# A change to a kernel

A Trainium2 kernel in Tile. Each change is traced through the code before it is run; then its result is given, and at the end why.

## The inputs

From the reference program:

~~~python
kernel_name = 'mk_conv_preact_d4_conv_nchw256_9f6c7f'
~~~

The reference program's inputs, by name, type and shape:

~~~text
x: float32 [4, 256, 64, 64]
L0_conv_conv_w: float32 [256, 256]
L0_conv_bn1_g: float32 [256]
L0_conv_bn1_b: float32 [256]
L0_conv_bn1_m: float32 [256]
L0_conv_bn1_v: float32 [256]
L0_conv_dw_w: float32 [256, 1, 3, 3]
L0_conv_dw_b: float32 [256]
L0_conv_dwbn_g: float32 [256]
L0_conv_dwbn_b: float32 [256]
L0_conv_dwbn_m: float32 [256]
L0_conv_dwbn_v: float32 [256]
L0_conv_off_w: float32 [72, 256]
L0_conv_off_b: float32 [72]
L0_conv_mask_w: float32 [36, 256]
L0_conv_mask_b: float32 [36]
L0_conv_inproj_w: float32 [256, 256]
L0_conv_inproj_b: float32 [256]
L0_conv_outproj_w: float32 [256, 256]
L0_conv_outproj_b: float32 [256]
L0_conv_bn2_g: float32 [256]
L0_conv_bn2_b: float32 [256]
L0_conv_bn2_m: float32 [256]
L0_conv_bn2_v: float32 [256]
L0_conv_se_down_w: float32 [64, 256]
L0_conv_se_down_b: float32 [64]
L0_conv_se_up_w: float32 [256, 64]
L0_conv_se_up_b: float32 [256]
L0_conv_fc1_w: float32 [1024, 256]
L0_conv_fc1_b: float32 [1024]
L0_conv_fc2_w: float32 [256, 1024]
L0_conv_fc2_b: float32 [256]
L1_conv_qkv_w: float32 [768, 256, 1, 1]
L1_conv_qkv_bn_scale: float32 [768]
L1_conv_qkv_bn_bias: float32 [768]
L1_conv_agg_dw_w: float32 [768, 1, 5, 5]
L1_conv_agg_dw_b: float32 [768]
L1_conv_agg_pw_w: float32 [768, 1, 1, 1]
L1_conv_agg_pw_b: float32 [768]
L1_conv_proj_w: float32 [256, 512, 1, 1]
L1_conv_proj_bn_scale: float32 [256]
L1_conv_proj_bn_bias: float32 [256]
L2_conv_weights: float32 [589824, 1]
L3_conv_theta_w: float32 [128, 256]
L3_conv_theta_b: float32 [128]
L3_conv_phi_w: float32 [128, 256]
L3_conv_phi_b: float32 [128]
L3_conv_g_w: float32 [128, 256]
L3_conv_g_b: float32 [128]
L3_conv_wz_w: float32 [256, 128]
L3_conv_wz_b: float32 [256]
~~~

## The kernel

This version passes the check below. Parts that the changes do not touch are left out, as marked.

~~~python
from contextlib import ExitStack
from functools import partial
from itertools import cycle
import concourse.bass as bass
import concourse.tile as tile
from concourse import mybir
from concourse.masks import make_identity
F32 = mybir.dt.float32
I32 = mybir.dt.int32
AF = mybir.ActivationFunctionType
ALU = mybir.AluOpType
AX = mybir.AxisListType
PSUM = bass.MemoryType.PSUM
DRAM = bass.MemoryType.DRAM
P = 128
N, C, H, W = 4, 256, 64, 64
HW = H * W
KT = C // P
NB = HW // 512
NT = HW // P
G, PT = 4, 9
Q = G * PT
CT = 8
NCH = NT // CT
RP, WR, UR, BR = 14, 4, 2, 16
RS, BP = RP * PT, RP * BR
BLOCKS = [(p0, min(BP, HW - p0)) for p0 in range(0, HW, BP)]
OB = 16
TY, TX = H + 2, W + 3
LEADS = 12, 14, 16, 18
SLOPE = 0.01
CONVOLVE, OFFSETS, BINARY = NB * 9 + 26, 60, 62
FEED = NB * 40 + 8
LINEAR, LAST = 930, 620
STEPS = 900
CONV, SECOND = NB * 22.5 + 11, 555
EPS_BN = 1e-5
EPS_GN = 1e-5
EPS_ATT = 1e-5
VEC = {}
_at = 0
for _name, _n in (
    ("bn_g", 6), ("bn_v", 6), ("bn_b", 6), ("bn_m", 6), ("dw_b", 2), ("outproj_b", 2),
    ("fc1_b", 8), ("fc2_b", 2), ("se_down_b", 1), ("se_up_b", 2),
    ("qkv_s", 6), ("qkv_b", 6), ("agg_dw_b", 6), ("agg_pw_w", 6), ("agg_pw_b", 6),
    ("proj_s", 2), ("proj_b", 2), ("theta_b", 1), ("phi_b", 1), ("wz_b", 2),
    ("dw3", 18), ("dw5", 150),
):
    VEC[_name] = (_at, _n)
    _at += _n
NVEC = _at
ROWS = {"inproj_b": (0, C), "offmask_b": (C, 3 * Q), "g_b": (C + 3 * Q, P)}
NROWS = C + 3 * Q + P
CON = {"bd": (0, P), "oh": (P, 16), "bx": (P + 16, Q), "by": (P + 16 + Q, CT * Q),
       "gi": (P + 16 + Q + CT * Q, Q), "sel": (P + 16 + 2 * Q + CT * Q, 4 * P),
       "own": (P + 16 + 2 * Q + CT * Q + 4 * P, OB)}
NCON = P + 16 + 2 * Q + CT * Q + 4 * P + OB
class Net:
    def __init__(self, ctx, tc, a, out):
        self.tc, self.nc, self.a, self.out, self.kept = tc, tc.nc, a, out, []
        e = ctx.enter_context
        self.cp = e(tc.tile_pool(name="const", bufs=1, side="left"))
        self.ps1 = e(tc.tile_pool(name="ps1", bufs=1, space=PSUM))
        self.mm = e(tc.tile_pool(name="mm", bufs=3, space=PSUM))
        self.banks, self.alone = cycle(["mm"]), False
        self.dp = e(tc.tile_pool(name="scratch", bufs=1, space=DRAM))
    def ps(self, name="ps"):
        tag = next(self.banks)
        return (self.mm if tag == "mm" else self.ps1).tile([P, 512], F32, name=name, tag=tag)
    def long(self):
        return self.ps1.tile([P, 512], F32, name="ps", tag=next(self.idle)) if self.alone else self.ps()
    def rsqrt(self, pool, v, eps, cols, name):
        nc = self.nc
        ve = pool.tile([P, cols], F32, name=name + "_ve")
        nc.vector.tensor_scalar(ve, v, eps, None, ALU.add)
        r = pool.tile([P, cols], F32, name=name + "_r")
        nc.scalar.activation(r, ve, AF.Sqrt)
        nc.vector.reciprocal(r, r)
        t = pool.tile([P, cols], F32, name=name + "_t")
# ... lines 80 to 82 left out
        nc.vector.tensor_tensor(r, r, t, ALU.mult)
        return r
    def stats(self, st, x, b):
        for k in range(KT):
            self.nc.vector.bn_stats(st[:, k, b, :], x[:, k])
    def groupnorm(self, pool, st, name):
        nc = self.nc
        mv = pool.tile([P, KT, 2], F32, name=name + "_mv")
# ... lines 91 to 95 left out
        mg = pool.tile([P, KT], F32, name=name + "_mg")
        nc.vector.tensor_copy(mg, pg[:, 0:KT])
        d = pool.tile([P, KT], F32, name=name + "_d")
# ... lines 99 to 105 left out
        bi = pool.tile([P, KT], F32, name=name + "_bi")
        nc.vector.scalar_tensor_tensor(bi, mg, -1.0, sc, ALU.mult, ALU.mult)
        yield 4
        return sc, bi
    def folded(self, pool, out, w, sc, bi, name):
        nc = self.nc
        n = w.shape[2] // P
        ps = self.ps(name + "_pb")
        for m in range(n):
            for k in range(KT):
                nc.tensor.matmul(ps[:, m:m + 1], w[:, k, m * P:(m + 1) * P], bi[:, k:k + 1], start=k == 0, stop=k == KT - 1)
        add = pool.tile([P, n], F32, name=name + "_add")
        nc.vector.tensor_copy(add, ps[:, 0:n])
        for k in range(KT):
            nc.scalar.activation(out[:, k], w[:, k], AF.Identity, scale=sc[:, k:k + 1])
        return add
    def block(self, pool, src, b, name, **more):
        t = pool.tile([P, KT, 512], F32, name=name, **more)
        self.nc.sync.dma_start(t, src[:, :, b * 512:(b + 1) * 512])
        return t
    def vec(self, name, i=0, n=1):
        at = VEC[name][0] + i
        return self.v[:, at:at + n]
    def con(self, name):
        at, n = CON[name]
        return self.cn[:, at:at + n]
    def row(self, name):
        at, n = ROWS[name]
        return self.rows[:, at:at + n]
    def depthwise(self, acc, src, w, k, rows, cols, r0, bias=None, step=lambda cost: cost, out=None):
        nc = self.nc
        for t in range(k * k):
            s = src[:, r0 + t // k:r0 + t // k + rows, t % k:t % k + cols]
            wt = w[:, t:t + 1]
            if t:
                to = acc if out is None or t < k * k - 1 else out
                nc.vector.scalar_tensor_tensor(to, s, wt, acc, ALU.mult, ALU.add)
            elif bias is not None:
                nc.vector.tensor_scalar(acc, s, wt, bias, ALU.mult, ALU.add)
            else:
                nc.vector.tensor_scalar(acc, s, wt, None, ALU.mult)
            if self.alone or t % 3 == 2 or t == k * k - 1:
                yield step(1.3 if self.alone else 3.9)
    def products(self, pool, acc, src, w, k, rows, cols, r0, bias, step):
        nc = self.nc
        for t in range(k * k):
            s = src[:, r0 + t // k:r0 + t // k + rows, t % k:t % k + cols]
            if t:
                m = pool.tile([P, rows, cols], F32, name="m", tag="product", bufs=3)
                nc.scalar.activation(m, s, AF.Copy, scale=w[:, t:t + 1])
                nc.gpsimd.tensor_tensor(acc, acc, m, ALU.add)
            else:
                nc.scalar.activation(acc, s, AF.Identity, bias=bias, scale=w[:, t:t + 1])
            yield step(0.5)
    def setup(self):
        nc, cp, a = self.nc, self.cp, self.a
        self.v = cp.tile([P, NVEC], F32, name="vec")
        nc.sync.dma_start(self.v, a["vec"])
        self.cn = cp.tile([P, NCON], F32, name="con")
        nc.sync.dma_start(self.cn, a["con"])
        self.rows = cp.tile([P, NROWS], F32, name="rows")
        nc.sync.dma_start(self.rows, a["rows"])
        self.ow = cp.tile([P, G, C], F32, name="ow")
        nc.sync.dma_start(self.ow, a["outproj_wT"])
        self.ident = cp.tile([P, P], F32, name="ident")
        make_identity(nc, self.ident)
        self.ones = cp.tile([P, P], F32, name="ones")
        nc.vector.memset(self.ones, 1.0)
        self.bd8 = cp.tile([P, P], F32, name="bd8")
# ... lines 175 to 177 left out
        sh = cp.tile([P, 6], F32, name="bn_sh")
# ... lines 179 to 188 left out
        self.low1 = cp.tile([P, 8], F32, name="low1")
        nc.vector.tensor_scalar(self.low1, self.vec("fc1_b", n=8), SLOPE, None, ALU.mult)
        self.b5 = cp.tile([P, 6], F32, name="b5")
        nc.vector.tensor_tensor(self.b5, self.vec("agg_dw_b", n=6), self.vec("agg_pw_w", n=6), ALU.mult)
        nc.vector.tensor_tensor(self.b5, self.b5, self.vec("agg_pw_b", n=6), ALU.add)
        self.zero = cp.tile([P, TX * 2], F32, name="zero")
        nc.vector.memset(self.zero, 0.0)
        dt = self.dp.tile
        im = range(N)
        self.tab = [dt([G, TY, TX, 2, 64], F32, name=f"tab{n}") for n in im]
# ... lines 199 to 205 left out
    def binarise(self):
        nc = self.nc
        parts = [(k, slice(t, t + 3)) for k in range(KT) for t in range(0, 9, 3)]
        with self.tc.tile_pool(name="bin", bufs=1, side="left") as sp, \
                self.tc.tile_pool(name="bin2", bufs=2, side="left") as bp:
            def real(part):
                k, t = part
                w = bp.tile([P, 3, C], F32, name="w")
                nc.sync.dma_start(w, self.a["w2T"][:, k, t])
                return w
            sums = sp.tile([P, 6, C], F32, name="sums")
            for i, part in enumerate(parts):
                w = real(part)
                yield 1
                t = bp.tile([P, 3, C], F32, name="t")
                nc.vector.scalar_tensor_tensor(t, w, -1.0, w, ALU.mult, ALU.max)
                nc.vector.tensor_reduce(sums[:, i], t.rearrange("p t o -> p o t"), AX.X, ALU.add)
                yield 2
# ... lines 224 to 226 left out
            scale = sp.tile([P, C], F32, name="scale")
            nc.scalar.activation(scale, ps[:, 0:C], AF.Copy, scale=1.0 / (C * 9))
            yield 2
            for part in parts:
                w = real(part)
                yield 1
                t = bp.tile([P, 3, C], F32, name="t")
                s = bp.tile([P, 3, C], F32, name="s")
# ... lines 235 to 237 left out
                yield 3
                nc.vector.tensor_scalar(t, w, -1.0, 1.0, ALU.max, ALU.min)
                nc.vector.tensor_tensor(s, s, t, ALU.subtract)
                nc.vector.tensor_tensor(s, s, t, ALU.add)
                yield 2
                u = bp.tile([P, 4, C], F32, name="u")
                nc.scalar.copy(u[:, 0], s[:, 0])
                nc.scalar.activation(u[:, 1], s[:, 2], AF.Copy, scale=-1.0)
                nc.scalar.activation(t[:, 0], s[:, 1], AF.Copy, scale=0.5)
# ... lines 247 to 251 left out
    def weights(self, pool):
        nc = self.nc
        w = {}
        for key, name, n in (("cw", "conv_wT", C), ("iw", "inproj_wT", C), ("mw", "offmask_wT", 3 * Q)):
            w[key] = pool.tile([P, KT, n], F32, name=key)
            nc.sync.dma_start(w[key], self.a[name])
        ps = self.ps()
        for m in range(KT):
            dg = pool.tile([P, P], F32, name=f"dg{m}")
            nc.vector.tensor_scalar(dg, self.ident, self.inv[:, m:m + 1], None, ALU.mult)
            nc.tensor.matmul(ps[:, m * P:(m + 1) * P], self.ones, dg, start=True, stop=True)
        for k in range(KT):
            nc.vector.tensor_tensor(w["cw"][:, k], w["cw"][:, k], ps[:, 0:C], ALU.mult)
        return w
    def convolve(self, n, w, sp, bp, pads, used):
        nc, a = self.nc, self.a
        src = a["x"][n].rearrange("(k p) s -> p k s", p=P)
        st = sp.tile([P, KT, NB, 6], F32, name="st")
# ... lines 270 to 272 left out
        for b in range(NB):
            xs.append(self.block(bp, src, b, "x", bufs=NB))
            self.stats(st, xs[b], b)
            yield 1.5
        sc, bi = yield from self.groupnorm(sp, st, "g0")
        cw = sp.tile([P, KT, C], F32, name="cwf")
        sh = self.folded(sp, cw, w["cw"], sc, bi, "g0")
        nc.vector.tensor_tensor(sh, sh, self.sh[:, 0:KT], ALU.add)
        low = sp.tile([P, KT], F32, name="low")
# ... lines 282 to 294 left out
        rw = lambda v: v.rearrange("p (r w) -> p r w", w=W)
        later, now = {}, 0
        def after(lag, f, *args):
            later.setdefault(now + lag, []).append(partial(f, *args))
        def write(to, v):
            if n:
                nc.sync.dma_start(to, v)
            else:
                self.kept.append((to, v))
        def convolved(b, x, yb, m):
            ps = self.ps1.tile([P, 512], F32, name="cv", tag="vk")
            for k in range(KT):
                nc.tensor.matmul(ps, cw[:, k, m * P:(m + 1) * P], x[:, k], start=k == 0, stop=k == KT - 1)
            t = bp.tile([P, 512], F32, name="lk")
            after(1, lambda: nc.scalar.activation(t, ps, AF.Identity, bias=low[:, m:m + 1], scale=SLOPE))
            after(1, lambda: nc.vector.scalar_tensor_tensor(yb[:, m], ps, sh[:, m:m + 1], t, ALU.add, ALU.max))
            after(2, spread, b, yb, m)
        def spread(b, yb, m):
            self.spread({c: p[:, m] for c, p in own.items()}, rw(yb[:, m]), b, 1)
            if m:
                write(self.y_d[n][:, :, b * 512:(b + 1) * 512], yb)
                c, h = divmod(b, 2)
                for ready in [c - 1] * (b > 0 and not h) + [c] * (b == NB - 1):
                    pads.append((n, ready, own.pop(ready)))
        def projected(b, x, yb, xo, j2):
            ps = self.ps().rearrange("p (r o) -> p r o", o=C)
            for r in range(2):
                for h in range(2):
                    at = (4 * h + 2 * j2 + r) * W
                    for k in range(KT):
                        nc.tensor.matmul(ps[64 * h:64 * h + 64, r], yb[:, k, at:at + W], w["iw"][:, k], start=k == 0, stop=k == KT - 1)
            after(1, added, b, x, yb, xo, j2, ps)
        def added(b, x, yb, xo, j2, ps):
# ... lines 328 to 331 left out
            if not j2:
                return
            for h in range(2):
                v = xo[64 * h:64 * h + 64]
# ... lines 336 to 342 left out
        def steps():
            last = None
            for b in range(NB + 1):
                if b < NB:
                    x = xs[b]
                    yb = bp.tile([P, KT, 512], F32, name="yc", bufs=3)
                for m in range(KT):
                    if b < NB:
                        if not m and (not b or b % 2 and b // 2 + 1 < NCH):
                            need[now + 1] = (b + 1) // 2
                        convolved(b, x, yb, m)
                    yield 2
                    if last:
                        if not m:
                            xo = bp.tile([P, G, 4, 64], F32, name="xo")
# ... lines 358 to 361 left out
        for cost in steps():
            yield cost
            now += 1
            if now in need:
                while len(own) + len(pads) - len(used) > 2:
                    yield 0
                own[need[now]] = new(need[now])
            for f in later.pop(now, ()):
                f()
    def shifts(self, first, last, mw, bp, pads, used):
        for i in range(first, last):
            while i >= len(pads):
                yield 0
            yield from self.offsets(*pads[i], mw, bp, used)
    def padded(self, pool, k, rows, pad, c, name="pad", **more):
        t = pool.tile([P, k, rows, W + 2 * pad], F32, name=name, **more)
        edges = [t[:, :, :, 0:pad], t[:, :, :, W + pad:]]
        edges += [t[:, :, 0:pad, pad:W + pad]] * (c == 0) + [t[:, :, rows - pad:, pad:W + pad]] * (c == NCH - 1)
        for v in edges:
            self.nc.vector.memset(v, 0.0)
        return t
    def spread(self, pads, v, b, pad, first=None):
        nc = self.nc
        c, h = divmod(b, 2)
        own = pads[c][:, pad + 8 * h:pad + 8 * h + 8, pad:W + pad]
        if first:
            first(own)
        else:
            nc.scalar.copy(own, v)
        if h and c + 1 < NCH:
            nc.scalar.copy(pads[c + 1][:, 0:pad, pad:W + pad], (own if first else v)[:, 8 - pad:8])
        if c and not h:
            nc.scalar.copy(pads[c - 1][:, 16 + pad:, pad:W + pad], (own if first else v)[:, 0:pad])
    def offsets(self, n, c, y, mw, bp, used):
        nc = self.nc
        t = bp.tile([P, KT, 1024], F32, name="t", bufs=1)
        for k in range(KT):
            acc = self.ps1.tile([P, 16, W], F32, name="agg", tag="agg")
            yield from self.depthwise(acc, y[:, k], self.w3[:, k], 3, 16, W, 0, bias=self.sh[:, 2 + k:3 + k])
            yield 2
            nc.scalar.activation(t[:, k], acc.rearrange("p r w -> p (r w)"), AF.Identity, scale=SLOPE)
            yield 2
            nc.vector.tensor_tensor(t[:, k], acc.rearrange("p r w -> p (r w)"), t[:, k], ALU.max)
            yield 3
        used.append(c)
        off = bp.tile([P, CT, 2 * Q], F32, name="off")
        ml = bp.tile([P, CT, Q], F32, name="ml")
        for h in range(2):
            ps = self.ps().rearrange("p (j o) -> p j o", o=P)
            for j in range(4):
                at = (4 * h + j) * P
                for k in range(KT):
                    nc.tensor.matmul(ps[:, j, 0:3 * Q], t[:, k, at:at + P], mw[:, k], start=k == 0, stop=k == KT - 1)
            ob = self.row("offmask_b").unsqueeze(1).to_broadcast([P, 4, 3 * Q])
            nc.vector.tensor_tensor(off[:, 4 * h:4 * h + 4], ps[:, :, 0:2 * Q], ob[:, :, 0:2 * Q], ALU.add)
# ... lines 417 to 419 left out
    def coordinates(self, bp, n, c, off, ml):
        nc = self.nc
        M = CT * Q
        loc = bp.tile([P, 2, M], F32, name="loc")
# ... lines 424 to 427 left out
        nc.vector.scalar_tensor_tensor(tq(loc[:, 1]), o4[:, :, :, 1], float(2 * CT * c), tq(self.con("by")), ALU.add, ALU.add)
        nc.vector.tensor_scalar(loc, loc, -1.0, float(W), ALU.max, ALU.min)
        li = bp.tile([P, 2, M], I32, name="li")
        nc.vector.tensor_copy(li, loc)
        f0 = bp.tile([P, 2, M], F32, name="f0")
        nc.vector.tensor_copy(f0, li)
        gt = bp.tile([P, 2, M], F32, name="gt")
# ... lines 435 to 439 left out
        t1 = bp.tile([P, M], F32, name="t1")
        nc.vector.scalar_tensor_tensor(t1, f0[:, 1], float(TX), f0[:, 0], ALU.mult, ALU.add)
        sd = bp.tile([P, CT, PT, G * 5], F32, name="sd")
# ... lines 443 to 448 left out
        mx = bp.tile([P, CT * G], F32, name="mx")
        bc = lambda v: v.unsqueeze(2).to_broadcast([P, CT * G, PT])
        nc.vector.tensor_reduce(mx, mg, AX.X, ALU.max)
        nc.vector.tensor_tensor(mg, mg, bc(mx), ALU.subtract)
        nc.scalar.activation(mg, mg, AF.Exp)
        yield 3
        nc.vector.tensor_reduce(mx, mg, AX.X, ALU.add)
        nc.vector.reciprocal(mx, mx)
        nc.vector.tensor_tensor(mg, mg, bc(mx), ALU.mult)
        yield 3
        mf = ml.rearrange("p t q -> p (t q)")
        wt = sd[:, :, :, G:].rearrange("p t q (g a b) -> p t g q a b", g=G, a=2)
        for xt, wx in ((0, w0[:, 0]), (1, loc[:, 0])):
            ax = bp.tile([P, M], F32, name="ax")
            nc.vector.tensor_tensor(ax, wx, mf, ALU.mult)
            for yt, wy in ((0, w0[:, 1]), (1, loc[:, 1])):
                nc.vector.tensor_tensor(wt[:, :, :, :, xt, yt], gq(ax), gq(wy), ALU.mult)
        nc.sync.dma_start(
            self.s_d[n][0:HW * PT].rearrange("(t p q) f -> p t (q f)", p=P, q=PT)[:, c * CT:(c + 1) * CT, :],
            sd.rearrange("p t q f -> p t (q f)"))
        yield 4
    def sample(self, n, ssum):
        nc, sp = self.nc, self.sp
        table = self.tab[n].rearrange("g y x s c -> (g y x) (s c)")
        blocks, images, at, dp, dT, po, later = {}, {}, {}, {}, {}, {}, {}
        def halves(name):
            t = self.ps1.tile([P, 2, 256], F32, name=name, tag=name)
            return cycle([t[:, 0], t[:, 1]])
        accs, dps = halves("acc"), halves("dp")
        def load(b):
            p0, np_ = BLOCKS[b]
            whole, part = np_ // RP, np_ % RP
            nr = whole + (part > 0)
            sl = sp.tile([P, BR, G * 5], F32, name="sl")
            rows = self.s_d[n][p0 * PT:p0 * PT + nr * RS, :].rearrange("(r p) f -> p r f", p=RS)
            more = self.s_d[n][p0 * PT + RS:p0 * PT + (nr + 1) * RS, :].rearrange("(r p) f -> p r f", p=RS)
            nc.sync.dma_start(sl[0:RS, 0:nr], rows)
            nc.sync.dma_start(sl[RS:P, 0:nr], more[0:P - RS])
            rounds = [(r, RP) for r in range(whole)] + [(whole, part)] * (part > 0)
            blocks[b] = sl, rounds
        def weigh(b, r):
            sl, rounds = blocks[b]
            nu = min(WR, len(rounds) - r)
            wm = self.gp.tile([P, WR, 4 * G, OB], F32, name="wm")
            sh = [P, nu, 4 * G, OB]
            nc.vector.tensor_tensor(
                wm[:, 0:nu], self.con("own").unsqueeze(1).unsqueeze(1).to_broadcast(sh),
                sl[:, r:r + nu, G:].unsqueeze(3).to_broadcast(sh), ALU.mult)
            return wm
        def gathered(sl, wm, acc, r):
            r4, acc = r % WR, acc[:, r % UR * P:(r % UR + 1) * P]
            g = self.gp.tile([P, G, 256], F32, name="g", bufs=7)
            for i in range(G):
                nc.gpsimd.indirect_dma_start(
                    out=g[:, i, :], out_offset=None, in_=table,
                    in_offset=bass.IndirectOffsetOnAxis(ap=sl.bitcast(I32)[:, r, i:i + 1], axis=0))
            for x in range(2):
                for i in range(G):
                    nc.tensor.matmul(acc[32 * i:32 * i + 32, :], wm[:, r4, 4 * i + 2 * x:4 * i + 2 * x + 2, :],
                                     g[:, i, x * P:(x + 1) * P], start=x == 0, stop=x == 1)
        def moved(acc, nu, u):
            at[u] = sp.tile([P, UR, P], F32, name="at")
            nc.scalar.copy(at[u].rearrange("p v c -> p (v c)")[:, 0:nu * P], acc[:, 0:nu * P])
        def turned(nu, u):
            dp[u] = next(dps).rearrange("p (v g s o) -> p v g s o", v=UR, g=G, s=2)
            for v in range(nu):
                nc.tensor.transpose(dp[u][:, v].rearrange("p g s o -> p (g s o)"), at[u][:, v], self.ident)
        def spread(unit, b, u):
            if b not in dT:
                p0, np_ = BLOCKS[b]
                dT[b] = sp.tile([P, G, BP], F32, name="dT", bufs=1)
                images[b] = sp.tile([P, KT, BP], F32, name="yb")
                nc.sync.dma_start(images[b][:, :, 0:np_], self.y_d[n][:, :, p0:p0 + np_])
            full = sum(1 for _, m in unit if m == RP)
            for v0, v1, m in ((0, full, RP), (full, len(unit), unit[-1][1])):
                for s in range(2):
                    if v0 < v1:
                        hs = slice(64 * s, 64 * s + 64)
                        q0 = RP * (unit[0][0] + v0)
                        nc.scalar.copy(
                            dT[b][hs, :, q0:q0 + m * (v1 - v0)].rearrange("p g (v o) -> p g v o", o=m),
                            dp[u][hs, v0:v1, :, s, 0:m].rearrange("p v g o -> p g v o"))
        def project(b, m):
            np_ = BLOCKS[b][1]
            po[m] = self.ps("po")
            for k in range(G):
                nc.tensor.matmul(po[m][:, 0:np_], self.ow[:, k, m * P:(m + 1) * P], dT[b][:, k, 0:np_], start=k == 0, stop=k == G - 1)
        def add(b, m):
            ym = images[b][:, m, 0:BLOCKS[b][1]]
            nc.vector.tensor_tensor(ym, po[m][:, 0:BLOCKS[b][1]], ym, ALU.add)
        def finish(b, m):
            p0, np_ = BLOCKS[b]
            ym = images[b][:, m, 0:np_]
            nc.scalar.activation(ym, ym, AF.Identity, bias=self.sh[:, 4 + m:5 + m],
                                 scale=self.inv[:, 4 + m:5 + m], accum_out=ssum[:, m, b:b + 1])
            if m == KT - 1:
                nc.sync.dma_start(self.x2_d[n][:, :, p0:p0 + np_], images[b][:, :, 0:np_])
        load(0)
        order = [(b, r) for b, (_, np_) in enumerate(BLOCKS) for r in range(-(-np_ // RP))]
        wm = weigh(0, 0)
        for i, (b, r) in enumerate(order):
            for f in later.pop(i, ()):
                f()
            sl, rounds = blocks[b]
            if r % UR == 0:
                acc = next(accs)
            gathered(sl, wm, acc, r)
            if r == 0 and b + 1 < len(BLOCKS):
                load(b + 1)
            ends = r + 1 == len(rounds)
            if r % WR == 0:
                if r + WR < len(rounds):
                    nxt = weigh(b, r + WR)
                elif b + 1 < len(BLOCKS):
                    nxt = weigh(b + 1, 0)
            if r % UR == UR - 1 or ends:
                unit = rounds[r - r % UR:r + 1]
                todo = [partial(moved, acc, len(unit), i), partial(turned, len(unit), i), partial(spread, unit, b, i)]
                todo = [(i + 1 + j + (j == 2 and r < UR), f) for j, f in enumerate(todo)]
                if ends:
                    todo += [(i + 4 + m + j, partial(f, b, m)) for m in range(KT) for j, f in enumerate((project, add, finish))]
                for j, f in todo:
                    later.setdefault(j, []).append(f)
            if r % WR == WR - 1 or ends:
                wm = nxt
            yield 1
        for i in sorted(later):
            for f in later[i]:
                f()
    def feedforward(self, n, ssum, st):
        nc, tc, a = self.nc, self.tc, self.a
        with tc.tile_pool(name=f"fa{n}", bufs=1, side="right") as sp, \
                tc.tile_pool(name=f"fb{n}", bufs=2, side="right") as bp:
            f1 = sp.tile([P, KT, 4 * C], F32, name="f1")
            nc.sync.dma_start(f1, a["fc1_wT"])
            f2 = sp.tile([P, 4 * KT, C], F32, name="f2")
            nc.sync.dma_start(f2, a["fc2_wT"])
            sd = sp.tile([P, KT, 64], F32, name="sd")
            nc.sync.dma_start(sd, a["se_down_wT"])
            su = sp.tile([64, C], F32, name="su")
            nc.sync.dma_start(su, a["se_up_wT"])
            mean = sp.tile([P, KT], F32, name="mean")
            nc.vector.tensor_reduce(mean, ssum, AX.X, ALU.add)
            nc.vector.tensor_scalar(mean, mean, 1.0 / HW, None, ALU.mult)
            ps = self.ps()
            for k in range(KT):
                nc.tensor.matmul(ps[0:64, 0:1], sd[:, k], mean[:, k:k + 1], start=k == 0, stop=k == KT - 1)
            dn = sp.tile([64, 1], F32, name="dn")
            nc.scalar.activation(dn, ps[0:64, 0:1], AF.Relu, bias=self.vec("se_down_b")[0:64])
            yield 2
            ex = sp.tile([P, KT], F32, name="ex")
# ... lines 600 to 607 left out
            def leave():
                if waits:
                    waits.pop()()
            def hidden(hm, m, ps, t):
                nc.vector.scalar_tensor_tensor(hm[:, m], ps, self.vec("fc1_b", m), t, ALU.add, ALU.max)
            def total(b, m, ps, xy):
                nc.vector.tensor_tensor(xy[:, m], xy[:, m], ps, ALU.add)
                if m == KT - 1:
                    self.stats(st, xy, b)
                    nc.sync.dma_start(self.x3_d[n][:, :, b * 512:(b + 1) * 512], xy)
            for b in range(NB):
                x2 = self.block(bp, self.x2_d[n], b, "x2f")
                xy = self.block(bp, self.xy_d[n], b, "xyf")
                hm = bp.tile([P, 4 * KT, 512], F32, name="hm", bufs=1)
                for m in range(4 * KT):
# ... lines 623 to 625 left out
                    t = bp.tile([P, 512], F32, name="lk")
                    nc.scalar.activation(t, ps, AF.Identity, bias=self.low1[:, m:m + 1], scale=SLOPE)
                    leave()
                    waits.append(partial(hidden, hm, m, ps, t))
                    yield 2.5
                leave()
                for m in range(KT):
                    ps = self.ps()
                    for k in range(4 * KT):
                        nc.tensor.matmul(ps, f2[:, k, m * P:(m + 1) * P], hm[:, k], start=k == 0, stop=k == 4 * KT - 1)
                        if k % 4 == 3:
                            leave()
                            yield 5
                    waits.append(partial(total, b, m, ps, xy))
            leave()
    def layer1(self, n, st, st2):
# ... lines 642 to 644 left out
        with tc.tile_pool(name=f"la{n}", bufs=1, side="right") as sp, \
                tc.tile_pool(name=f"lb{n}", bufs=2, side="right") as bp:
            qw = sp.tile([P, KT, 3 * C], F32, name="qw")
            nc.sync.dma_start(qw, a["qkv_wT"])
            pw = sp.tile([P, 4, C], F32, name="pw")
# ... lines 650 to 655 left out
            ln = sp.tile([P, 4, P], F32, name="ln")
            ld = sp.tile([P, 4, 2, 32], F32, name="ld")
            nc.vector.memset(ld, 0.0)
            later, count, aside = [], 0, None
            room = lambda bufs, more=1: bufs + more * self.alone
            def step(cost, chains=False):
                nonlocal count
                count += chains
                if later and (not self.alone or count % 2 or not chains):
                    later.pop(0)()
                if chains:
                    if count % 8 == 6 if self.alone else count in LEADS:
                        next(made, None)
                    if count % 2 and aside:
                        next(aside, None)
                return cost
            sums = self.ps1.tile([P, 2, 2, P], F32, name="vk", tag="vk")
            ks = [sp.tile([P, 2, NB], F32, name=f"ks{t}") for t in range(2)]
            ready = []
            def rows():
                for t, tiles in enumerate(((2, 4), (3, 5), (0, 1))):
                    new = lambda c: [self.padded(bp, 1, 20, 2, c, f"pad{i}", bufs=room(3, 2)) for i in range(2)]
                    pads = {0: new(0)}
                    for b in range(NB):
                        c, h = divmod(b, 2)
                        x = self.block(bp, self.x3_d[n], b, "xr")
                        if h and c + 1 < NCH:
                            pads[c + 1] = new(c + 1)
                        got = []
                        for i, m in enumerate(tiles):
# ... lines 686 to 690 left out
                            if t < 2:
                                v = bp.tile([P, 512], F32, name="v", tag=f"v{i}")
                                added = {} if i else {"accum_out": ks[t][:, 0, b:b + 1]}
                                nc.scalar.activation(v, ps, AF.Relu, **bn, **added)
                                self.spread(dst, rw(v), b, 2)
                                got.append(v)
                            else:
                                self.spread(dst, None, b, 2, lambda own: nc.scalar.activation(own, rw(ps), AF.Relu, **bn))
                            if i:
                                if got:
                                    outer(t, 0, *got, t == 0 and b == 0, False)
                                for j in [c - 1] * (b > 0 and not h) + [c] * (b == NB - 1):
                                    ready.append((t, tiles, j, [p[:, 0] for p in pads.pop(j)]))
                            yield
            def aggregate(pd, i, name, done, relu=True, **more):
                acc = self.ps1.tile([P, 16, W], F32, name="agg", tag="agg")
                out = bp.tile([P, 16, W], F32, name=name, tag="ag", bufs=3)
                yield from self.depthwise(acc, pd, self.w5[:, i], 5, 16, W, 0, bias=self.b5[:, i:i + 1],
                                          step=lambda cost: step(cost, True), out=out)
                end(out, done, relu, **more)
            def products(pd, i, name, done, relu=True, **more):
                out = bp.tile([P, 16, W], F32, name=name, tag="av2", bufs=3)
                yield from self.products(bp, out, pd, self.w5[:, i], 5, 16, W, 0, self.b5[:, i:i + 1], lambda cost: cost)
                end(out, done, relu, **more)
            def end(out, done, relu, **more):
                if relu:
                    later.append(lambda: nc.scalar.activation(out, out, AF.Relu, **more))
                done(out)
            def outer(t, kind, kv, vv, first, last):
                at = [slice(i, i + 256) for i in range(0, kv.shape[1], 256)]
                kts = []
                def turned(cs):
                    pt = self.ps("pt").rearrange("p (s j c) -> p s j c", s=2, j=2)
                    for j in range(2):
                        nc.tensor.transpose(pt[:, 0, j], kv[:, cs][:, j * P:(j + 1) * P], self.ident)
                        nc.tensor.transpose(pt[:, 1, j], vv[:, cs][:, j * P:(j + 1) * P], self.ident)
                    kts.append(bp.tile([P, 2, 2, P], F32, name="kt", tag="kt", bufs=4))
                    nc.scalar.copy(kts[-1], pt)
                def added(i):
                    for j in range(2):
                        nc.tensor.matmul(sums[:, t, kind], kts[i][:, 0, j], kts[i][:, 1, j],
                                         start=first and i + j == 0, stop=last and i + 1 == len(at) and j == 1,
                                         skip_group_check=True)
                def both(i):
                    if i < len(at):
                        turned(at[i])
                    if i:
                        added(i - 1)
                later.extend(partial(both, i) for i in range(len(at) + 1))
            def summed(t):
                for kind in range(2):
                    j = 2 * kind + t
                    nc.vector.tensor_tensor(ln[:, j], sums[:, t, kind], self.con("bd"), ALU.mult)
                    kk = sp.tile([P, 1], F32, name=f"kk{j}")
                    nc.vector.tensor_reduce(kk, ks[t][:, kind, 0:(NB, NCH)[kind]], AX.X, ALU.add)
                    for h in range(2):
                        nc.vector.tensor_scalar(ld[:, j, h, 16 * h:16 * h + 16], self.con("oh"), kk, None, ALU.mult)
            def output(c, qp, aq):
                qh = [[q[:, 2 + 8 * h:10 + 8 * h, 2:W + 2] for q in qp] + [v[:, 8 * h:8 * h + 8, :] for v in aq] for h in range(2)]
                rd, xv, ot = [], [], {}
                def dens():
                    pd = self.ps("den")
                    for h in range(2):
                        for j in range(4):
                            nc.tensor.matmul(pd[32 * j:32 * j + 32], ld[:, j, h], qh[h][j], start=h == 0, stop=h == 1)
                    rd.append(bp.tile([P, 512], F32, name="rd", tag="v1"))
                    nc.vector.tensor_scalar(rd[0], pd, EPS_ATT, None, ALU.add)
                    nc.vector.reciprocal(rd[0], rd[0])
                def head(h, j):
                    if not j:
                        xv.append(self.block(bp, self.x3_d[n], 2 * c + h, "xq", bufs=1))
                    pn = self.ps("num")
                    nc.tensor.matmul(pn, ln[:, j], qh[h][j], start=True, stop=True)
                    hs, i = slice(64 * (j // 2), 64 * (j // 2) + 64), 2 * h + j % 2
                    pb = self.ps("rden")
                    nc.tensor.matmul(pb, self.con("sel")[hs, i * P:(i + 1) * P], rd[0][hs], start=True, stop=True)
                    ot[h, j] = bp.tile([P, 512], F32, name="ot", tag="kt", bufs=4)
                    nc.scalar.copy(ot[h, j], pn)
                    nc.vector.tensor_tensor(ot[h, j], ot[h, j], pb, ALU.mult)
                def proj(h, m):
                    b, x = 2 * c + h, xv[h]
                    ps = self.ps()
                    for j in range(4):
                        nc.tensor.matmul(ps, pw[:, j, m * P:(m + 1) * P], ot[h, j], start=j == 0, stop=j == 3)
                    r = bp.tile([P, 512], F32, name="pr", tag="v0")
                    nc.scalar.activation(r, ps, AF.Relu, bias=self.vec("proj_b", m), scale=self.vec("proj_s", m))
                    nc.vector.tensor_tensor(x[:, m], x[:, m], r, ALU.add)
                    if m == KT - 1:
                        self.stats(st2, x, b)
                        nc.sync.dma_start(self.x4_d[n][:, :, b * 512:(b + 1) * 512], x)
                later.append(dens)
                for h in range(2):
                    later.extend([partial(head, h, j) for j in range(4)] + [partial(proj, h, m) for m in range(KT)])
            def chains():
                for _ in range(3 * NCH):
                    while not ready:
                        next(made)
                        yield None
                    t, tiles, c, pd = ready.pop(0)
                    got = {}
                    def done(i, v, t=t, c=c, pd=pd, got=got):
                        got[i] = v
                        if len(got) < 2:
                            return
                        if t == 2:
                            return output(c, pd, [got[0], got[1]])
                        outer(t, 1, fl(got[0]), fl(got[1]), False, c == NCH - 1)
                        if c == NCH - 1:
                            later.append(partial(summed, t))
                    for i, m in enumerate(tiles):
                        more = {} if t == 2 or i else {"accum_out": ks[t][:, 1, c:c + 1]}
                        yield pd[i], m, ("ak", "av")[i], partial(done, i), t == 2 or not i, more
            made, number = rows(), 0
            if self.alone:
                for _ in range(8):
                    next(made)
                    yield step(1)
            every = chains()
            def chain():
                while not (args := next(every)):
                    yield step(3)
                return args
            while number < 6 * NCH:
                count = 0 if not self.alone and number % 2 == 0 else count
                *args, more = yield from chain()
                if self.alone:
# ... lines 817 to 820 left out
                    yield from aggregate(*args, **more)
                    while next(aside, None):
                        pass
                    number += 3
                else:
                    yield from aggregate(*args, **more)
                    number += 1
            while later:
                yield step(4)
    def layer2(self, n, st, st3, side="left"):
        nc, tc = self.nc, self.tc
        with tc.tile_pool(name=f"ca{n}", bufs=1, side=side) as sp, \
                tc.tile_pool(name=f"cb{n}", bufs=2, side=side) as bp:
            w = sp.tile([P, KT, 3, 4, C], F32, name="w2")
# ... lines 835 to 837 left out
            def normed(b):
                lo, hi = max(8 * b - 1, 0), min(8 * b + 9, H)
                xp = bp.tile([P, KT, 10, W + 2], F32, name="xp", bufs=1)
                for v in [xp[:, :, :, 0:1], xp[:, :, :, W + 1:]] + [xp[:, :, 0:1, 1:W + 1]] * (b == 0) \
                        + [xp[:, :, 9:10, 1:W + 1]] * (b == NB - 1):
                    nc.vector.memset(v, 0.0)
                for k in range(KT):
                    v = xp[:, k, lo - 8 * b + 1:hi - 8 * b + 1, 1:W + 1]
                    nc.sync.dma_start(v, self.x4_d[n][:, k, lo * W:hi * W].rearrange("p (r w) -> p r w", w=W))
                    nc.scalar.activation(v, v, AF.Identity, bias=bi[:, k:k + 1], scale=sc[:, k:k + 1])
                d = xp.rearrange("p k r (x d) -> p k r x d", d=2)
                return [d[:, :, :, c // 2:c // 2 + W // 2, c % 2] for c in range(4)]
            def parts(d):
                v = bp.tile([P, 4, KT, 10, W // 2], F32, name="xd")
                add(v[:, 0], d[0], d[2], ALU.subtract)
                add(v[:, 1], d[1], d[3], ALU.subtract)
                yield
                add(v[:, 2], d[1], d[2])
                add(v[:, 3], d[2], d[1], ALU.subtract)
                yield v
            def leave(b, m, half, ps, xv):
                y = xv[:, m].rearrange("p (q d) -> p d q", d=2)
                if not half:
                    nc.vector.tensor_tensor(y, y, ps, ALU.add)
                    return
                nc.vector.tensor_tensor(y, y, ps[:, 0:1].to_broadcast([P, 2, 256]), ALU.add)
                nc.vector.tensor_tensor(y[:, 0], y[:, 0], ps[:, 1], ALU.add)
                nc.vector.tensor_tensor(y[:, 1], y[:, 1], ps[:, 1], ALU.subtract)
                if m == KT - 1:
                    self.stats(st3, xv, b)
                    nc.sync.dma_start(self.x5_d[n][:, :, b * 512:(b + 1) * 512], xv)
# ... lines 869 to 871 left out
            for b in range(NB):
                v, xv = d, self.block(bp, self.x4_d[n], b, "x4")
                ahead = iter(())
                for m in range(KT):
                    for half in range(2):
                        ps = self.long().rearrange("p (e q) -> p e q", e=2)
                        for i in range(12):
# ... lines 879 to 881 left out
                            if i % 3 == 2:
                                if before and (i > 2 or not self.alone):
                                    before.pop()()
                                if i == 5 and b + 1 < NB:
                                    if not (m or half):
                                        ahead = parts(normed(b + 1))
                                    elif half:
                                        d = next(ahead)
                                yield 1.4
                        before.append(partial(leave, b, m, half, ps, xv))
            before.pop()()
    def layer3(self, n, st, wide=False):
        nc, tc, a = self.nc, self.tc, self.a
        M = HW // 4
        with tc.tile_pool(name=f"na{n}", bufs=1, side="left") as sp, \
                tc.tile_pool(name=f"nb{n}", bufs=2, side="left") as bp:
            tw = sp.tile([P, KT, P], F32, name="tw")
            nc.sync.dma_start(tw, a["theta_wT"])
            fw = sp.tile([P, KT, P], F32, name="fw")
            nc.sync.dma_start(fw, a["phi_wT"])
            gw = sp.tile([P, KT, P], F32, name="gw")
            nc.sync.dma_start(gw, a["g_wT"])
            ww = sp.tile([P, C], F32, name="ww")
            nc.sync.dma_start(ww, a["wz_wT"])
            sc, bi = yield from self.groupnorm(sp, st, "g3")
            sc1 = sp.tile([P, KT], F32, name="sc1")
            nc.vector.tensor_scalar(sc1, sc, 1.0, None, ALU.add)
            bi1 = sp.tile([P, KT], F32, name="bi1")
            nc.vector.tensor_tensor(bi1, bi, self.vec("wz_b", n=2), ALU.add)
            bb = sp.tile([P, KT, P], F32, name="bb")
# ... lines 912 to 915 left out
            gb = sp.tile([P, P], F32, name="gb")
# ... lines 917 to 924 left out
            th = sp.tile([P, HW], F32, name="th")
            ph = sp.tile([P, M], F32, name="ph")
            gt = sp.tile([P, 8, P], F32, name="gt")
            def first(b):
# ... lines 929 to 933 left out
                m1 = bp.tile([P, KT, 256], F32, name="m1", tag="pe")
# ... lines 935 to 937 left out
                xq = bp.tile([P, KT, P], F32, name="xq", tag="m2")
# ... lines 939 to 941 left out
            def then(b, xq):
                ps = self.ps()
                for k in range(KT):
                    nc.tensor.matmul(ps[:, 0:P], fw[:, k], xq[:, k], start=k == 0, stop=k == KT - 1)
                for k in range(KT):
                    nc.tensor.matmul(ps[:, P:2 * P], xq[:, k], gw[:, k], start=k == 0, stop=k == KT - 1)
                nc.scalar.activation(ph[:, b * P:(b + 1) * P], ps[:, 0:P], AF.Identity, bias=fb)
                nc.vector.tensor_tensor(gt[:, b], ps[:, P:2 * P], gb, ALU.add)
# ... lines 950 to 957 left out
            for b in range(NB):
                m2 = bp.tile([P, 512], F32, name="m2")
                for j in range(4):
                    if not wide:
                        s = [self.ps("s") for _ in range(2)]
                    elif j % 2:
                        s = self.ps1.tile([P, 2, 512], F32, name="s", tag="agg")
                        s = [s[:, i] for i in range(2)]
                    else:
                        s = [self.ps1.tile([P, 512], F32, name="s", tag=tag) for tag in ("acc", "dp")]
                    mx = bp.tile([P, 3], F32, name="mx3")
# ... lines 969 to 973 left out
                    pe = bp.tile([P, M], F32, name="pe")
                    den = bp.tile([P, 3], F32, name="den3")
# ... lines 976 to 980 left out
                    pT = bp.tile([P, 8, P], F32, name="pT")
# ... lines 982 to 999 left out
    def run(self):
        self.setup()
        tile = lambda name, shape: self.cp.tile(shape, F32, name=name)
# ... lines 1003 to 1008 left out
        def second(n):
            yield from conv(n)
            yield from pooled(n)
        def beside(steps, number, *works):
            spent, open_ = [0] * len(works), set(range(len(works)))
            def advance(share):
                for j in sorted(open_):
                    work, total, lo, hi = works[j]
                    while j in open_ and lo <= share and spent[j] < total * (share - lo) / (hi - lo) or share >= hi:
                        cost = next(work, None)
                        if cost is None:
                            open_.discard(j)
                        if not cost:
                            break
                        spent[j] += cost
# ... lines 1024 to 1027 left out
        rounds = sum(-(-n_ // RP) for _, n_ in BLOCKS)
        E = mybir.EngineType
        ordered = lambda: self.tc.manual_schedule(engines={E.PE, E.DVE, E.Activation, E.Pool})
        behind = lambda n: [(feed(n), FEED, 0, 0.2), (linear(n), LINEAR, 0.2, 1)]
        with self.tc.tile_pool(name="gather", bufs=2, side="left") as self.gp, \
                self.tc.tile_pool(name="samp", bufs=2, side="left") as self.sp:
            with self.tc.tile_pool(name="pw", bufs=1, side="right") as wp, \
                    self.tc.tile_pool(name="pa", bufs=1, side="right") as sp, \
                    self.tc.tile_pool(name="pb", bufs=2, side="right") as bp:
# ... lines 1037 to 1053 left out
        for _ in pooled(N - 1, True):
            pass
def build(tc, a, out):
    with ExitStack() as ctx:
        Net(ctx, tc, a, out).run()
def arrays(x, **w):
# ... lines 1060 to 1062 left out
    def lhsT(m):
        o, i = m.shape
        return asc(m.T.reshape(i // P, P, o).transpose(1, 0, 2))
    def cols(v):
        return v.reshape(-1, P).T
# ... lines 1068 to 1098 left out
    return {
# ... lines 1100 to 1106 left out
        "outproj_wT": asc(np.tile(w[l0 + "outproj_w"].T.reshape(G, 64, C).transpose(1, 0, 2), (2, 1, 1))),
# ... lines 1108 to 1119 left out
def kernel(**inputs):
# ... lines 1121 to 1125 left out
    a = {k: nc.dram_tensor(f"in_{k}", v.shape, mybir.dt.from_np(v.dtype), kind="ExternalInput").ap()
         for k, v in sent.items()}
    out = nc.dram_tensor("out", (N, C, HW), F32, kind="ExternalOutput").ap()
# ... lines 1129 to 1133 left out
~~~

## The check

Each version is built for the chip and then run in the instruction-level simulator with its race detector on. The run must end, and the outputs must be finite and agree with the reference within bounds. A version can fail by a data race, a semaphore race, a deadlock, NaN or inf, wrong values, a read of memory that it has not written, or a refusal by the build. The simulator fills memory that was never written with NaN and refuses most reads of bytes that still belong to an earlier tile. Tile gives a tile its slot at its first write; tiles of one tag take their slots in the order in which the code first writes them, while other ready work may be reordered; a deadlock over slots is found when the kernel is built.

## Change 1, to the kernel above

~~~diff
--- before.py
+++ after.py
@@ -22,7 +22,8 @@
 Q = G * PT
 CT = 8
 NCH = NT // CT
-RP, WR, UR, BR = 14, 4, 2, 16
+RP, WR, BR = 14, 4, 16
+MOVED, TURNED, SPREAD, PROJECTED = 2, 4, 6, 7
 RS, BP = RP * PT, RP * BR
 BLOCKS = [(p0, min(BP, HW - p0)) for p0 in range(0, HW, BP)]
 OB = 16
@@ -471,10 +472,10 @@
         nc, sp = self.nc, self.sp
         table = self.tab[n].rearrange("g y x s c -> (g y x) (s c)")
         blocks, images, at, dp, dT, po, later = {}, {}, {}, {}, {}, {}, {}
-        def halves(name):
-            t = self.ps1.tile([P, 2, 256], F32, name=name, tag=name)
-            return cycle([t[:, 0], t[:, 1]])
-        accs, dps = halves("acc"), halves("dp")
+        def quarters(name):
+            t = self.ps1.tile([P, 4, P], F32, name=name, tag=name)
+            return cycle([t[:, i] for i in range(4)])
+        accs, dps = quarters("acc"), quarters("dp")
         def load(b):
             p0, np_ = BLOCKS[b]
             whole, part = np_ // RP, np_ % RP
@@ -496,7 +497,7 @@
                 sl[:, r:r + nu, G:].unsqueeze(3).to_broadcast(sh), ALU.mult)
             return wm
         def gathered(sl, wm, acc, r):
-            r4, acc = r % WR, acc[:, r % UR * P:(r % UR + 1) * P]
+            r4 = r % WR
             g = self.gp.tile([P, G, 256], F32, name="g", bufs=7)
             for i in range(G):
                 nc.gpsimd.indirect_dma_start(
@@ -506,28 +507,22 @@
                 for i in range(G):
                     nc.tensor.matmul(acc[32 * i:32 * i + 32, :], wm[:, r4, 4 * i + 2 * x:4 * i + 2 * x + 2, :],
                                      g[:, i, x * P:(x + 1) * P], start=x == 0, stop=x == 1)
-        def moved(acc, nu, u):
-            at[u] = sp.tile([P, UR, P], F32, name="at")
-            nc.scalar.copy(at[u].rearrange("p v c -> p (v c)")[:, 0:nu * P], acc[:, 0:nu * P])
-        def turned(nu, u):
-            dp[u] = next(dps).rearrange("p (v g s o) -> p v g s o", v=UR, g=G, s=2)
-            for v in range(nu):
-                nc.tensor.transpose(dp[u][:, v].rearrange("p g s o -> p (g s o)"), at[u][:, v], self.ident)
-        def spread(unit, b, u):
+        def moved(acc, u):
+            at[u] = sp.tile([P, P], F32, name="at", bufs=3)
+            nc.scalar.copy(at[u], acc)
+        def turned(u):
+            t = next(dps)
+            nc.tensor.transpose(t, at.pop(u), self.ident)
+            dp[u] = t.rearrange("p (g s o) -> p g s o", g=G, s=2)
+        def spread(b, r, m, u):
             if b not in dT:
                 p0, np_ = BLOCKS[b]
                 dT[b] = sp.tile([P, G, BP], F32, name="dT", bufs=1)
                 images[b] = sp.tile([P, KT, BP], F32, name="yb")
                 nc.sync.dma_start(images[b][:, :, 0:np_], self.y_d[n][:, :, p0:p0 + np_])
-            full = sum(1 for _, m in unit if m == RP)
-            for v0, v1, m in ((0, full, RP), (full, len(unit), unit[-1][1])):
-                for s in range(2):
-                    if v0 < v1:
-                        hs = slice(64 * s, 64 * s + 64)
-                        q0 = RP * (unit[0][0] + v0)
-                        nc.scalar.copy(
-                            dT[b][hs, :, q0:q0 + m * (v1 - v0)].rearrange("p g (v o) -> p g v o", o=m),
-                            dp[u][hs, v0:v1, :, s, 0:m].rearrange("p v g o -> p g v o"))
+            for s in range(2):
+                hs = slice(64 * s, 64 * s + 64)
+                nc.scalar.copy(dT[b][hs, :, RP * r:RP * r + m], dp[u][hs, :, s, 0:m])
         def project(b, m):
             np_ = BLOCKS[b][1]
             po[m] = self.ps("po")
@@ -550,8 +545,7 @@
             for f in later.pop(i, ()):
                 f()
             sl, rounds = blocks[b]
-            if r % UR == 0:
-                acc = next(accs)
+            acc = next(accs)
             gathered(sl, wm, acc, r)
             if r == 0 and b + 1 < len(BLOCKS):
                 load(b + 1)
@@ -561,14 +555,11 @@
                     nxt = weigh(b, r + WR)
                 elif b + 1 < len(BLOCKS):
                     nxt = weigh(b + 1, 0)
-            if r % UR == UR - 1 or ends:
-                unit = rounds[r - r % UR:r + 1]
-                todo = [partial(moved, acc, len(unit), i), partial(turned, len(unit), i), partial(spread, unit, b, i)]
-                todo = [(i + 1 + j + (j == 2 and r < UR), f) for j, f in enumerate(todo)]
-                if ends:
-                    todo += [(i + 4 + m + j, partial(f, b, m)) for m in range(KT) for j, f in enumerate((project, add, finish))]
-                for j, f in todo:
-                    later.setdefault(j, []).append(f)
+            todo = [(MOVED, partial(moved, acc, i)), (TURNED, partial(turned, i)), (SPREAD + (r == 0), partial(spread, b, *rounds[r], i))]
+            if ends:
+                todo += [(PROJECTED + j, partial(f, b, m)) for m in range(KT) for j, f in enumerate((project, add, finish))]
+            for j, f in todo:
+                later.setdefault(i + j, []).append(f)
             if r % WR == WR - 1 or ends:
                 wm = nxt
             yield 1
~~~

### Trace

**Step 1. The hunks in order.**
- Constants: `UR` goes; `MOVED, TURNED, SPREAD, PROJECTED = 2, 4, 6, 7` arrive.
- `halves` becomes `quarters`: tags `acc` and `dp` stay one bank each, now `[P, 4, P]` with four 128-column views.
- `gathered`: the slice of `acc` by `r % UR` goes; the caller passes a quarter.
- `moved`: `at` becomes `[P, P]` with bufs=3 and copies one round.
- `turned`: one transpose, `at.pop(u)`, and `dp[u]` viewed as `p g s o`.
- `spread`: signature `(b, r, m, u)`, one copy per partition half.
- Loop: `next(accs)` every round, and three deferred calls per round. At a block's end, project/add/finish run at +7/+8/+9 for both `m`, where the old offsets were staggered by `m`.

**Step 2. Shapes and arguments.**
A quarter is 128 fp32, 512 B, so four fill the 2 KiB bank. The matmul output is `acc[32 * i:32 * i + 32, :]`, 32 by 128. Its moving operand `g[:, i, x * P:(x + 1) * P]` has 128 columns. The transpose is 128 by 128 fp32 into a 128-column view. Splitting 128 into g=4, s=2, o=16 is exact. `partial(spread, b, *rounds[r], i)` expands to `(b, r, m, i)`, matching the signature. The last round of block 18 has m = 64 - 56 = 8 and writes columns 56..63 of `dT`. Full rounds write 14r..14r+13. Together they cover 0..np_-1, which is what `project` reads. ScalarE reads PSUM and writes SBUF, which is legal.

**Step 3. Does a start flag destroy a neighbour's partial sum?**
The Trainium skill's PSUM page says a first matmul clears the written bits of the whole bank in the quadrants it writes. For each round the code issues x=0 for the four quadrants, then x=1 for the four. Matmuls run in program order, and no other matmul targets the `acc` bank between them. A later round clears bits of finished quarters only, leaving their data. Transposes use the separate `dp` bank and accumulate nothing. The sums stay whole.

**Step 4. Reuse of `acc` quarters.**
Round 0 writes quarter 0 and `moved` reads it at index 2. Round 4 rewrites it at index 4. At middle round 100 the copy is at 102 and the rewrite at 104. Round 292 is copied in the final flush at key 294. Each read is traced before its overwrite. ScalarE reading one quarter while TensorE writes another would collide in the bank, but Tile orders same-bank accesses of two engines within a tensor.

**Step 5. `at` and `dp` lifetimes.**
At index t the list holds `turned(t-4)`, appended first, then `moved(t-2)`. Live `at` tiles after `turned` are t-3 and the new t-2, so three slots suffice. The pop follows the write by two indices. `dp` quarter u%4 is written at u+4 and again at u+8; its read is at u+6, or u+7 for r=0. That closes. The space for `at` falls from 2048 to 1536 bytes per partition.

**Step 6. Is `dT` allocated before its use and kept long enough?**
Block 0: r=0 spreads at 7, and r=1 at 1+6=7, appended later, so r=0 creates `dT`. With block end e, the last spread is at e+6 and both projects at e+7. The next block starts at e+1, so its first spread is at e+8. The single `dT` slot is reused after both projects. For blocks 17 and 18, e=287, projects are at 294 and block 18's first spread at 295. Block 18 ends at 292: last spread 298, projects 299. The flush is sorted, so the order holds. `yb` of block b finishes at e+9 while block b+1 takes the second slot at e+8; two slots hold both.

**Step 7. Output chain.**
At e+8 both adds run and at e+9 both finishes, m=0 then m=1, with the store after m=1. `po[m]` is overwritten in the dictionary only by the next block, at least five rounds later (12 against 8 after the last full block's e). Correct.

**Step 8. Can two live `po` tiles exhaust `mm`?**
Formerly add(0) preceded project(1), so one `po` stood open across a yield. Now two of the three `mm` slots stay held from e+7 to e+8, across other work. `feedforward` holds one earlier `ps`. It can run, so no cycle. In `layer1.head`, `pn` takes the free slot and `pb` can wait for the ScalarE copy of `pn`, which does not need `pb`. If slots come back as they are freed, that progresses.

**Step 9. The tighter combination.**
`projected` in `convolve` also holds one `ps` across a yield until `added`. With both `po` open, an `offsets` matmul at that moment would find no slot. Its VectorE reader, `nc.vector.tensor_tensor(off[:, 4 * h:4 * h + 4]...)`, would precede both releasing reads in the ordered queue, and that is a cycle. It needs `sample`, `convolve` and `offsets` in one `beside` at one exact index. The calls in `run`, part of `beside` and any other setting of `self.banks` are left out, so the coincidence cannot be established.

**Step 10. Names.**
No printed use of `UR` remains; uses in left-out lines are unseen. `at`, `dp`, `dT` and `images` are each filled before their reads.

**Step 11. Weighing.**
Values, bank accumulation, quarter reuse and the short last block all close. The riskiest new access is the pair of open `po` tiles. In the printed companions `feedforward` and `layer1`, readers placed ahead of the adds release the remaining slot. The residual risk is a slot deadlock in the unseen interleaving. The forecast is a pass, with deadlock as the chief alternative.

Verdict before the run: it passes the check (chance of passing: 62 in 100).

### Result

The version deadlocked.

~~~text
DeadlockException: Deadlock detected!
Tile xq_33539 (needed by I-33540, InstDMACopy from kernel.py::125) is waiting for a slot of tag 'xq' (without tag= or offset=, a tile's tag is its name) of pool 'lb1' (bufs=1); all of that tag's slots are held by xq_33237.
Tile yb_28887 (needed by I-28888, InstDMACopy from kernel.py::522) is waiting for a slot of tag 'yb' (without tag= or offset=, a tile's tag is its name) of pool 'samp' (bufs=2); all of that tag's slots are held by yb_27368, yb_28114.
Tile sl_28536 (needed by I-28537, InstDMACopy from kernel.py::486) is waiting for a slot of tag 'sl' (without tag= or offset=, a tile's tag is its name) of pool 'samp' (bufs=2); all of that tag's slots are held by sl_27054, sl_27797.
Tile xr_28865 (needed by I-28866, InstDMACopy from kernel.py::125) is waiting for a slot of tag 'xr' (without tag= or offset=, a tile's tag is its name) of pool 'lb1' (bufs=2); all of that tag's slots are held by xr_28007, xr_28644.
Tile ps_28097 (needed by I-28098, InstMatmult from kernel.py::679) is waiting for a slot of tag 'mm' of pool 'mm' (bufs=3); all of that tag's slots are held by po_28062, po_28067, ps_28018.
Tile g_28443 (needed by I-28446, InstDMACopy from kernel.py::503) is waiting for a slot of tag 'g' (without tag= or offset=, a tile's tag is its name) of pool 'gather' (bufs=7); all of that tag's slots are held by g_28123, g_28172, g_28227, g_28261, g_28303, g_28349, g_28395.
If the tiles on a line above must be live at the same time, raise bufs= for their tag or give some of them another tag.
  line 1120, in kernel: with tile.TileContext(nc) as tc:
~~~

## Trying a fix

The `mm` line is decisive: `ps_28097` waits while `po_28062`, `po_28067` and `ps_28018` hold all three slots. Nine lines were lost, so its line 679 is old line 688, a left-out line of `rows` in `layer1`. `PROJECTED + j` without `m` queues both `project` calls at e+7 and both `add` calls at e+8. Other work is traced between them, so the matmul precedes the adds that free two slots. `ps_28018` likely belongs to `layer2`, whose `leave` is also deferred. Readers ordered behind the blocked matmul's dependents never run; the full `g`, `sl`, `yb` and `xr` lists follow. A repair must free `po` before yielding. Restaggering by `m` would still leave one open beside the two tiles of `head`; pairing project with add leaves none.

~~~diff
--- before.py
+++ after.py
@@ -558,5 +558,5 @@
             todo = [(MOVED, partial(moved, acc, i)), (TURNED, partial(turned, i)), (SPREAD + (r == 0), partial(spread, b, *rounds[r], i))]
             if ends:
-                todo += [(PROJECTED + j, partial(f, b, m)) for m in range(KT) for j, f in enumerate((project, add, finish))]
+                todo += [(PROJECTED + j, partial(f, b, m)) for m in range(KT) for j, f in ((0, project), (0, add), (1, finish))]
             for j, f in todo:
                 later.setdefault(i + j, []).append(f)
~~~

At e+7 the order becomes project 0, add 0, project 1, add 1, so no `po` is open across a yield; one free slot is enough, and both `finish` calls at e+8 follow the adds. `dT` is still read before the next block's first spread at e+8, and `yb` is released earlier. No tile grows. The remaining risk is another slot cycle in left-out works that the first deadlock hid, which weighs little. Chance of passing: 86 in 100.

The patched version passed the check.

The run confirms that pairing each `project` with its `add` ends the deadlock; the patched version was not run on a chip. It does not show who held `ps_28018` or which instruction closed the cycle: `layer2` was a guess. That the waiting matmul stands in `rows` follows from the line number in the message, though the line itself is left out. "A repair must free `po` before yielding" was too strict: the kernel above keeps one `po` open across a yield and passes the check. The patch cures the fault for the check. It gives up the one-round gap between `project` and `add`; the per-round stages stay.

## Why change 1 failed

The message gives the deciding rule: a tile's first write waits until a slot of its tag is free, so the reads that free at least one slot must be able to run without that write: they may lie neither behind it nor behind what needs its result in the ordered engines. Before the change, `i + 4 + m + j` put `add(b, 0)` ahead of `project(b, 1)` at one index, so only one `po` crossed each yield and two slots were left to the companions.

On a chip. The build stops while the instructions are being ordered, so no program exists and nothing reaches a chip.

The trace in hindsight. Step 8 went wrong. It counted two of three `mm` slots held, then cleared `layer1` by looking only at `head`: "`pb` can wait for the ScalarE copy of `pn`". That assumes that the third slot is free for `pn` or comes back. `layer1` also takes `mm` slots in `dens`, `proj`, `turned` and, by line 679 of the message, in `rows`, and none of these was tested against a third slot held by another work.

Step 9 had the right mechanism, a waiting matmul with the releasing reads behind it, but tied it to `convolve` and `offsets`; the run failed beside `layer1`. In the patched version no `po` crosses a yield, so the hold of step 9 is not formed there. Step 11 repeated the claim of step 8 that readers ahead of the adds release the remaining slot, and so ranked the deadlock too low. The index counts of steps 4 to 6 stand.

To carry over. When a change to deferred calls makes a generator hold one more slot of a shared tag across a yield, count the slots left and follow every user of that tag in each companion, including what its reader must wait for on the ordered engines. Check also that a shifted last reader, such as `project`, need not wait for the next write of a single-slot tile like `dT`.
